# A change to a kernel

A Trainium2 kernel in raw Bass. Each change is traced through the code before it is run; then its result is given, and at the end why.

## The inputs

From the reference program:

~~~python
kernel_name = 'mk_gnn_preln_d1_gnn_r32_7f1e64'
_drawn_inputs = setup_inputs
def setup_inputs(seed: int=0):
    np.random.seed(seed)
    _w = jnp.asarray
    def _rec_inputs():
        import jax
        import jax.numpy as jnp
        _gk = jax.random.key(seed)
        x = -0.0003929 + 0.9999 * jax.random.normal(jax.random.fold_in(_gk, 1), (512, 1024), jnp.float32)
        _s = jax.random.randint(jax.random.fold_in(_gk, 2), (4096,), 0, 512, jnp.int32)
        _d = jax.random.randint(jax.random.fold_in(_gk, 3), (4096,), 0, 512, jnp.int32)
        _loop = jnp.arange(512, dtype=jnp.int32)
        src = jnp.concatenate([_s, _d, _loop])
        dst = jnp.concatenate([_d, _s, _loop])
        _o = jnp.argsort(dst, stable=True)
        src = src[_o]
        dst = dst[_o]
        return (x, src, dst)
    x, src, dst = _rec_inputs()
    def _L0_gnn_setup():
        import jax, jax.numpy as jnp
        import numpy as np
        NH, NO = (128, 384)
        N = NH + NO
        E_HH, E_OO, E_HO = (256, 1280, 512)
        E = E_HH + E_OO + E_HO
        D = 1024
        key = jax.random.key(seed)
        ks = jax.random.split(key, 12)
        w = lambda k, s: jax.random.normal(k, s, jnp.float32) * 0.02
        return {'n_f': jax.random.normal(ks[0], (N, D), jnp.float32), 'W_hh': w(ks[1], (2 * D, D)), 'b_hh': jnp.zeros((D,), jnp.float32), 'W_oo': w(ks[2], (2 * D, D)), 'b_oo': jnp.zeros((D,), jnp.float32), 'W_ho': w(ks[3], (2 * D, D)), 'b_ho': jnp.zeros((D,), jnp.float32), 'W_a': w(ks[4], (D, 1)), 'b_a': jnp.zeros((1,), jnp.float32), 'W_hn': w(ks[5], (2 * D, D)), 'b_hn': jnp.zeros((D,), jnp.float32), 'W_on': w(ks[6], (2 * D, D)), 'b_on': jnp.zeros((D,), jnp.float32), 'edge_src': jax.random.randint(ks[7], (E,), 0, N, jnp.int32), 'edge_dst': jax.random.randint(ks[8], (E,), 0, N, jnp.int32)}
    _L0_gnn_all = _L0_gnn_setup()
    _L0_gnn_in = {k: v for k, v in _L0_gnn_all.items() if k in ('W_hh', 'b_hh', 'W_oo', 'b_oo', 'W_ho', 'b_ho', 'W_a', 'b_a', 'W_hn', 'b_hn', 'W_on', 'b_on')}
    del _L0_gnn_all
    return {'x': x, 'src': src, 'dst': dst, 'L0_gnn_W_hh': _L0_gnn_in['W_hh'], 'L0_gnn_b_hh': _L0_gnn_in['b_hh'], 'L0_gnn_W_oo': _L0_gnn_in['W_oo'], 'L0_gnn_b_oo': _L0_gnn_in['b_oo'], 'L0_gnn_W_ho': _L0_gnn_in['W_ho'], 'L0_gnn_b_ho': _L0_gnn_in['b_ho'], 'L0_gnn_W_a': _L0_gnn_in['W_a'], 'L0_gnn_b_a': _L0_gnn_in['b_a'], 'L0_gnn_W_hn': _L0_gnn_in['W_hn'], 'L0_gnn_b_hn': _L0_gnn_in['b_hn'], 'L0_gnn_W_on': _L0_gnn_in['W_on'], 'L0_gnn_b_on': _L0_gnn_in['b_on']}
def setup_inputs(seed=0):
    import zlib
    import numpy as np
    out = dict(_drawn_inputs(seed))
    spreads = {'L0_gnn_b_hh': (0.0, 2.0),
     'L0_gnn_b_oo': (0.0, 2.0),
     'L0_gnn_b_ho': (0.0, 0.8),
     'L0_gnn_b_hn': (0.0, 0.1),
     'L0_gnn_b_on': (0.0, 0.1)}
    factors = {'L0_gnn_W_hh': 8.0, 'L0_gnn_W_oo': 8.0, 'L0_gnn_W_ho': 6.667, 'L0_gnn_W_a': 6.285}
    for name, (base, spread) in spreads.items():
        noise = np.random.default_rng([zlib.crc32(name.encode()), seed]).standard_normal(out[name].shape)
        drawn = base * np.exp(spread * noise) if base else spread * noise
        out[name] = jnp.asarray(drawn.astype(out[name].dtype))
    for name, factor in factors.items():
        out[name] = (out[name] * factor).astype(out[name].dtype)
    return out
~~~

## The kernel

This version passes the check below. Parts that the changes do not touch are left out, as marked.

~~~python
import concourse.bass as bass
from concourse import mybir
from contextlib import ExitStack
P = 128
N, D = 512, 1024
NB = N // P
KT = D // P
HALF = 512
NHALF = D // HALF
E_HH, E_OO = 256, 1280
E_HO = 8704 - E_HH - E_OO
T_HH, T_OO, T_HO = E_HH // P, E_OO // P, E_HO // P
# ... lines 13 to 39 stand in the diff
    n -= T_HO
    return T_HO + OO_RUNS[n % SLOTS] + n // SLOTS
def build(nc, x, src, dst, w_chunks, biases, w_a, b_a, out):
    f32, f32r, bf16, f16 = mybir.dt.float32, mybir.dt.float32r, mybir.dt.bfloat16, mybir.dt.float16
    i32, i16 = mybir.dt.int32, mybir.dt.int16
    ALU = mybir.AluOpType
    ACT = mybir.ActivationFunctionType
    AX = mybir.AxisListType
    def dram(name, shape):
        return nc.dram_tensor(name, shape, f32, kind="Internal").ap()
    h_dram = dram("h_dram", (N, D))
    node_tab = {"ho": (dram("p_ho", (N, D)), dram("q_ho", (N, D))),
                "oo": (dram("p_oo", (N, D)), dram("q_oo", (N, D)))}
    pair_tab = {k: dram(f"pairs_{k}", (N * N, 1)) for k in ("ho", "oo", "hh")}
    with ExitStack() as ctx:
        def sb(name, shape, dt):
            return ctx.enter_context(nc.sbuf_tensor(name, shape, dt))
        def shared(*specs):
            got = []
            for spec in specs[:-1]:
                with nc.sbuf_tensor(*spec) as t:
                    got.append(t)
            return got + [sb(*specs[-1])]
        def sem(name):
            return ctx.enter_context(nc.semaphore(name))
        h_t = sb("h_t", [P, 2, KT, N], f32r)
        g_raw, raw = shared(("g_raw", [P, RAW, KC, HALF], f32r), ("raw", [P, RAW, KC, HALF], f32))
# ... lines 67 to 86 stand in the diff
        att_hi, att_lo = att_t[:, 1], att_t[:, 0]
        wa = sb("wa", [P, D], f32)
        ba = sb("ba", [P, 1], f32)
        ident = sb("ident", [P, P], f32)
        warm = sb("warm", [P, 1], f32)
        node_row = sb("node_row", [P, N], f16)
        i_src = sb("i_src", [P, T_ALL], i32)
        i_dst = sb("i_dst", [P, T_ALL], i32)
        f_src = sb("f_src", [P, T_ALL], f32)
        step_at = sb("step_at", [P, T_ALL], f32)
        f_dst = sb("f_dst", [P, T_ALL], f32)
        dst_block = sb("dst_block", [P, 2, T_ALL], i32)
        dst_at = sb("dst_at", [P, 2, T_ALL], f32)
# ... lines 100 to 104 left out
        logit_half = sb("logit_half", [P, NHALF, T_HH], f32)
        logit_hh = sb("logit_hh", [P, T_HH], f32)
# ... lines 107 to 111 left out
        edge_p, edge_q = gath[:, 0], gath[:, 1]
        x_sb = gath[:, 0]
        tab_sb = [stage[:, 0], gath[:, 0, 0:2, :].rearrange("p a (b n) -> p (a b) n", n=N), stage[:, 1]]
        att = gath[:, 1, 2:4, :].rearrange("p a (b n) -> p (a b) n", n=N)
        bank = [ctx.enter_context(nc.psum_tensor(f"bank{i}", [P, HALF], f32)) for i in range(8)]
        s_x = [sem(f"x_landed{b}") for b in range(NB)]
        s_idx, s_const, s_bias, s_tabs = sem("indices_landed"), sem("constants_landed"), sem("bias_landed"), sem("pair_tables_cleared")
        s_warm = sem("warm_ready")
# ... lines 120 to 126 stand in the diff
        s_pst, s_qst = sem("p_stored"), sem("q_stored")
        s_steps, s_diff = sem("src_steps_ready"), sem("counts_ready")
        s_one, s_oused, s_cev = sem("onehot_ready"), sem("onehot_used"), sem("counts_evacuated")
        s_prow = [sem(f"p_rows_landed{i}") for i in range(SLOTS)]
        s_qrow = [sem(f"q_rows_landed{i}") for i in range(SLOTS)]
        s_esum, s_logit, s_scat = sem("edge_summed"), sem("logit_ready"), sem("logits_scattered")
        s_node = sem("node_row_ready")
        s_hhlog, s_hhscat = sem("hh_logits_ready"), sem("hh_scattered")
        s_hhev, s_hhhalf = sem("hh_evacuated"), sem("hh_half_logits")
        s_weighed, s_esums = sem("early_exps_weighed"), sem("early_exps_summed")
        s_part = sem("partial_ready")
        s_xre, s_ghi, s_glo = sem("x_reloaded"), sem("g_hi_ready"), sem("g_lo_ready")
        s_tab = [sem(f"table_loaded_{kind}") for kind in pair_tab]
        s_peak, s_exp, s_att, s_attr = sem("peak_ready"), sem("exp_ready"), sem("att_ready"), sem("att_transposed")
        s_athi, s_atlo = sem("att_hi"), sem("att_lo")
        s_fin, s_out, s_stored = sem("product_ready"), sem("out_ready"), sem("out_stored")
        s_dve = sem("vector_step")
# ... lines 144 to 147 left out
        def _(sp):
            for b in range(NB):
                sp.dma_start(x_sb[:, b], x[b * P:(b + 1) * P, :]).then_inc(s_x[b], 16)
            for c in range(2):
                sp.dma_start(raw[:, c], w_chunks[c]).then_inc(s_raw[c], 16)
# ... lines 153 to 156 left out
            for c in range(2, RAW):
                sp.dma_start(raw[:, c], w_chunks[c]).then_inc(s_raw[c], 16)
            sp.dma_start(wa[:, :], w_a.to_broadcast((P, D))).then_inc(s_const, 16)
            sp.dma_start(ba[:, :], b_a.to_broadcast((P, 1))).then_inc(s_const, 16)
            for n in range(2):
                sp.dma_start(bias[:, n], biases[n:n + 1, :].to_broadcast((P, D))).then_inc(s_bias, 16)
            sp.wait_ge(s_h, NB)
            sp.dma_start(blocks(h_dram), h_sb[:, :, :]).then_inc(s_hd, 16)
# ... lines 165 to 168 left out
            for c in range(RAW, CHUNKS):
                sp.wait_ge(s_wused, c - RAW + 1)
                sp.dma_start(raw[:, c % RAW], w_chunks[c]).then_inc(s_raw[c % RAW], 16)
            for n in range(NB * NHALF):
                b, half = ORDER[n // NHALF], n % NHALF
                sp.wait_ge(s_out, n + 1)
                sp.dma_start(out[b * P:(b + 1) * P, half * HALF:(half + 1) * HALF],
                             partial[:, b, half * HALF:(half + 1) * HALF]).then_inc(s_stored, 16)
            sp.wait_ge(s_stored, 16 * NB * NHALF)
        @block.scalar
        def _(act):
# ... lines 180 to 183 left out
                nc.scalar.activation(rstd[:, 1, b:b + 1], rstd[:, 0, b:b + 1], ACT.Sqrt).then_inc(s_std, 1)
            for b in range(NB):
                if b % 2 == 0:
                    std(b)
                    std(b + 1)
                act.wait_ge(s_norm, b // 2 + 1)
                nc.scalar.activation(h_sb[:, b], x_sb[:, b], ACT.Relu, bias=rstd[:, 3, b:b + 1],
                                     scale=rstd[:, 2, b:b + 1]).then_inc(s_h, 1)
# ... lines 192 to 201 stand in the diff
                    nc.scalar.activation(h_t[:, 0, k], bank[k][:, :], ACT.Copy).then_inc(s_thi, 1)
            split_hi(0, (0,))
            transposed_hi(0)
            split_hi(0, (1,))
            transposed_hi(KT // 2)
            act.sem_inc(s_qev, 1)
            def store_half(tab, half, side):
                act.dma_start(blocks(tab)[:, :, half * HALF:(half + 1) * HALF], stage[:, side]
                              ).then_inc((s_pst, s_qst)[side], 16)
            def store_p(n, kind):
                act.wait_ge(s_pev, n + 2)
                store_half(node_tab[kind][0], n % 2, 0)
            def evacuate_q(n, kind):
                act.wait_ge(s_wused, 4 * (n + 1))
                if n:
                    act.wait_ge(s_qst, 16 * n)
# ... lines 218 to 221 left out
                i.then_inc(s_qev, 1)
                act.wait_ge(s_qev, n + 2)
                store_half(node_tab[kind][1], n % 2, 1)
            for c in range(1, 4):
                split_hi(c)
            store_p(0, "ho")
            split_hi(4)
            evacuate_q(0, "ho")
            split_hi(5)
            split_hi(6)
            split_hi(7)
            store_p(1, "ho")
# ... lines 234 to 286 stand in the diff
            for c in range(28, 36):
                split_hi(c)
            def g_hi(q):
                act.wait_ge(s_wused, PH_G + 2 * q + 2)
                if q == 1:
                    act.wait_ge(s_part, 2)
                for b in range(NB):
                    i = nc.scalar.activation(g_split[q][0][:, b], bank[4 * (q % 2) + b][:, :], ACT.Copy)
                i.then_inc(s_ghi, 1)
            def exps(kind, ready, bias_at, order=range(NB)):
                act.wait_ge(s_peak, ready)
                for b in order:
                    nc.scalar.activation(tab_sb[kind][:, b], tab_sb[kind][:, b], ACT.Exp,
                                         bias=peak[:, bias_at, b:b + 1]).then_inc(s_exp, 1)
# ... lines 301 to 313 left out
            act.wait_ge(s_wused, CHUNKS)
            for half in range(NHALF):
                act.dma_start(x_again[:, half], blocks(x)[:, :, half * HALF:(half + 1) * HALF]).then_inc(s_xre, 16)
            for n, b in enumerate(ORDER):
                act.wait_ge(s_attr, n + 1)
                nc.scalar.activation(att_hi[:, b], bank[b][:, :], ACT.Copy).then_inc(s_athi, 1)
        @block.vector
        def _(dve):
            steps = [0]
            def step(i):
                steps[0] += 1
                i.then_inc(s_dve, 1)
                dve.wait_ge(s_dve, steps[0])
            def variance(b):
# ... lines 328 to 332 left out
                nc.vector.tensor_scalar(rstd[:, 0, b:b + 1], mv[:, b, 1:2], EPS, None, ALU.add).then_inc(s_var, 1)
            for b in range(0, NB, 2):
# ... lines 335 to 337 left out
                dve.wait_ge(s_std, b + 2)
                var, half, r = (rstd[:, n, pair] for n in range(3))
                step(nc.vector.reciprocal(r, half))
                step(nc.vector.tensor_tensor(half, r, r, ALU.mult))
                step(nc.vector.tensor_tensor(half, half, var, ALU.mult))
                step(nc.vector.tensor_scalar(half, half, -0.5, 1.5, ALU.mult, ALU.add))
                step(nc.vector.tensor_tensor(r, r, half, ALU.mult))
                nc.vector.scalar_tensor_tensor(out=rstd[:, 3, pair], in0=mv[:, pair, 0], scalar=-1.0, in1=r,
# ... lines 346 to 355 stand in the diff
                    dve.wait_ge(s_thi, k + 1)
                    nc.vector.tensor_tensor(h_t[:, 1, k], bank[k][:, :], h_t[:, 0, k].bitcast(f32), ALU.subtract
                                            ).then_inc(s_tlo, 1)
            split_lo(0, (0,))
            transposed_lo(0)
            dve.sem_inc(s_pev, 1)
            split_lo(0, (1,))
            transposed_lo(KT // 2)
            split_lo(1)
# ... lines 365 to 382 left out
            nc.vector.scalar_tensor_tensor(out=pair_hh[:, :], in0=f_dst[:, T_NODE:T_ALL], scalar=float(N),
                                           in1=f_src[:, T_NODE:T_ALL], op0=ALU.mult, op1=ALU.add).then_inc(s_index, 1)
            def evacuate_p(n, half, slot):
                dve.wait_ge(s_wused, 4 * n + 2)
# ... lines 387 to 390 left out
            def edges(n):
                slot, at = n % SLOTS, column(n)
                dve.wait_ge(s_prow[slot], 16 * (n // SLOTS) + 16)
                dve.wait_ge(s_qrow[slot], 16 * (n // SLOTS) + 16)
                p, q = edge_p[:, slot], edge_q[:, slot]
                for cols in (slice(0, HALF), slice(HALF, D)):
                    i = nc.vector.tensor_tensor(p[:, cols], p[:, cols], q[:, cols], ALU.add)
                i.then_inc(s_esum, 1)
                dve.wait_ge(s_esum, n + 1)
                nc.vector.scalar_tensor_tensor(out=p, in0=p, scalar=0.0, in1=wa[:, :], op0=ALU.max, op1=ALU.mult,
                                               accum_out=logit[:, at:at + 1]).then_inc(s_logit, 1)
            split_lo(2)
            split_lo(3)
            dve.wait_ge(s_bias, 32)
            dve.wait_ge(s_tabs, 48)
            evacuate_p(0, 0, 0)
            for c in range(4, 7):
                split_lo(c)
            dve.wait_ge(s_const, 32)
            split_lo(7)
# ... lines 411 to 522 stand in the diff
                    dve.wait_ge(s_wused, PH_TOP + 4 * half + 4)
                    for b in range(NB):
                        i = nc.vector.tensor_tensor(partial[:, b, half * HALF:(half + 1) * HALF], bank[4 * half + b][:, :],
                                                    bias[:, min(b, 1), half * HALF:(half + 1) * HALF], ALU.add)
                    i.then_inc(s_part, 1)
            def g_lo(q):
                dve.wait_ge(s_ghi, q + 1)
                if q in (1, 2):
                    dve.wait_ge(s_wused, CHUNKS - 5 + 2 * q)
                for b in range(NB):
                    i = nc.vector.tensor_tensor(g_split[q][1][:, b], bank[4 * (q % 2) + b][:, :],
# ... lines 534 to 536 left out
            def early_peak(kind, to):
                dve.wait_ge(s_tab[kind], 16)
                return nc.vector.tensor_reduce(to, tab_sb[kind], AX.X, ALU.max)
            for j in range(7):
# ... lines 541 to 547 left out
                if j == PEAK_HO:
# ... lines 549 to 551 left out
                    nc.vector.tensor_scalar(bias1, m, -1.0, ba[:, 0:1], ALU.mult, ALU.add).then_inc(s_peak, 1)
# ... lines 553 to 564 left out
            nc.vector.tensor_scalar(bias2, pk_hh, -1.0, ba[:, 0:1], ALU.mult, ALU.add).then_inc(s_peak, 1)
# ... lines 566 to 571 left out
            for n, b in enumerate(ORDER):
# ... lines 573 to 575 left out
                nc.vector.scalar_tensor_tensor(out=att[:, b], in0=tab_sb[0][:, b], scalar=drop_exp[:, b:b + 1],
                                               in1=tab_sb[1][:, b], op0=ALU.mult, op1=ALU.add,
                                               accum_out=den[:, 0, b:b + 1]).then_inc(s_att, 1)
# ... lines 579 to 583 left out
            step(nc.vector.reciprocal(den[:, 1], den[:, 0]))
            dve.wait_ge(s_xre, 32)
            for n in range(NB * NHALF):
                b, half = ORDER[n // NHALF], n % NHALF
                cols = slice(half * HALF, (half + 1) * HALF)
                dve.wait_ge(s_fin, n + 1)
                step(nc.vector.scalar_tensor_tensor(out=partial[:, b, cols], in0=bank[(4 + n) % 8][:, :],
                                                    scalar=den[:, 1, b:b + 1], in1=partial[:, b, cols],
                                                    op0=ALU.mult, op1=ALU.add))
                nc.vector.scalar_tensor_tensor(out=partial[:, b, cols], in0=partial[:, b, cols], scalar=0.0,
                                               in1=x_again[:, half, b], op0=ALU.max, op1=ALU.add).then_inc(s_out, 1)
# ... lines 595 to 603 stand in the diff
                for k in range(KT):
                    i = nc.tensor.transpose(bank[k][:, b * P:(b + 1) * P], h_sb[:, b, k * P:(k + 1) * P], ident[:, :])
                    if b == NB - 1:
# ... lines 607 to 613 stand in the diff
                        pe.wait_ge(s_pev, 1 + body + i)
# ... lines 615 to 621 stand in the diff
                        if j < 2 and base == PH_HO:
                            pe.wait_ge(s_tlo, max(kk + 1, KT // 2))
                        for b in range(NB):
                            m = products(bank[4 * (j // 2) + b][:, :], h_t[:, 0, kk, b * P:(b + 1) * P],
                                         h_t[:, 1, kk, b * P:(b + 1) * P], base + 4 * i + j, k, kk == 0, kk == KT - 1)
# ... lines 627 to 642 stand in the diff
                        side, kk = divmod(2 * k + j, KT)
                        for e in range(T_HH):
                            i = nc.tensor.transpose(bank[k][:, (2 * j + e) * P:(2 * j + e + 1) * P],
                                                    hh_rows[:, 2 * side + e, kk * P:(kk + 1) * P], ident[:, :])
                    i.then_inc(s_tr, 1)
            pe.wait_ge(s_pev, 3)
            pe.wait_ge(s_hh_rows, 64)
# ... lines 650 to 678 stand in the diff
                        for b in (range(0, 1) if j % 2 == 0 else range(1, NB)):
                            m = products(bank[4 * half + b][:, :], h_t[:, 0, kk, b * P:(b + 1) * P],
                                         h_t[:, 1, kk, b * P:(b + 1) * P], PH_TOP + 4 * half + j, k, kk == 0, kk == KT - 1)
                    m.then_inc(s_wused, 1)
            for q in range(4):
                if q < 2:
                    pe.wait_ge(s_part, q + 1)
                else:
                    pe.wait_ge(s_glo, q - 1)
                for j in range(2):
                    for k in range(KC):
                        weights(PH_G + 2 * q + j, k)
                        kk = KC * j + k
# ... lines 692 to 694 left out
                    m.then_inc(s_wused, 1)
# ... lines 696 to 702 left out
            for n in range(NB * NHALF):
                b, half = ORDER[n // NHALF], n % NHALF
                g_parts = g_split[half if b else 2 + half]
                pe.wait_ge(s_atlo, n // NHALF + 1 if n < 4 else NB)
                for a in range(NB):
                    hi, lo = att_hi[:, b, a * P:(a + 1) * P], att_lo[:, b, a * P:(a + 1) * P]
                    to = bank[(4 + n) % 8][:, :]
# ... lines 710 to 714 left out
        def _(pool):
            nc.gpsimd.memset(warm[:, :], 1.0).then_inc(s_warm, 1)
            nc.gpsimd.memset(stage[:, 0], EMPTY).then_inc(s_empty, 1)
# ... lines 718 to 721 left out
            nc.gpsimd.affine_select(out=ident[:, :], in_=ident[:, :], compare_op=ALU.not_equal, fill=1.0, base=0,
                                    pattern=[[-1, P]], channel_multiplier=1).then_inc(s_iota, 1)
            pool.wait_ge(s_index, 1)
            pool.wait_ge(s_hd, 16)
            pool.wait_ge(s_tr, KT)
# ... lines 727 to 732 left out
            def load_table(kind):
                name = ("ho", "oo", "hh")[kind]
                pool.dma_start(tab_sb[kind], pair_tab[name].rearrange("(b p n) o -> p b (n o)", p=P, n=N)
                               ).then_inc(s_tab[kind], 16)
            def p_rows(n):
                kind, slot, at = "ho" if n < T_HO else "oo", n % SLOTS, column(n)
# ... lines 739 to 741 left out
            def q_rows(n):
                kind, slot, at = "ho" if n < T_HO else "oo", n % SLOTS, column(n)
                nc.gpsimd.indirect_dma_start(edge_q[:, slot], None, node_tab[kind][1][:, :],
                                             bass.IndirectOffsetOnAxis(ap=q_index[:, at:at + 1], axis=0),
                                             bounds_check=N - 1, oob_is_err=False).then_inc(s_qrow[slot], 16)
            def scatter(n):
                kind, at = "ho" if n < T_HO else "oo", column(n)
                nc.gpsimd.indirect_dma_start(pair_tab[kind][:, :], bass.IndirectOffsetOnAxis(ap=cell[:, at:at + 1], axis=0),
                                             logit[:, at:at + 1], None).then_inc(s_scat, 16)
            pool.wait_ge(s_tabs, 48)
            pool.wait_ge(s_norm, 2)
            pool.wait_ge(s_pst, 32)
            for n in range(SLOTS):
                p_rows(n)
            pool.wait_ge(s_qst, 32)
            for n in range(SLOTS):
                q_rows(n)
            for n in range(SLOTS, T_NODE + SLOTS):
                if n == T_HO:
                    pool.wait_ge(s_pst, 64)
                    pool.wait_ge(s_qst, 64)
                if n == HH_AT:
                    pool.wait_ge(s_hhlog, 1)
                    for e in range(T_HH):
                        if e:
                            pool.wait_ge(s_hhscat, 16 * e)
                        nc.gpsimd.indirect_dma_start(pair_tab["hh"][:, :],
# ... lines 769 to 782 stand in the diff
                    load_table(0)
            pool.wait_ge(s_scat, 16 * T_NODE)
            load_table(1)
            pool.wait_ge(s_weighed, 1)
            for b in ORDER:
                nc.gpsimd.tensor_tensor(tab_sb[0][:, b], tab_sb[0][:, b], tab_sb[2][:, b], ALU.add).then_inc(s_esums, 1)
def kernel(x, src, dst, L0_gnn_W_hh, L0_gnn_b_hh, L0_gnn_W_oo, L0_gnn_b_oo, L0_gnn_W_ho, L0_gnn_b_ho,
# ... lines 790 to 796 left out
    order = [chunks(w, 0, 4, half) for w in (L0_gnn_W_ho, L0_gnn_W_oo, L0_gnn_W_hh) for half in range(NHALF)]
# ... lines 798 to 812 left out
~~~

## The check

Each version is built for the chip and then run in the instruction-level simulator with its race detector on. The run must end, and the outputs must be finite and agree with the reference within bounds. A version can fail by a data race, a semaphore race, a deadlock, NaN or inf, wrong values, a read of memory that it has not written, or a refusal by the build. The simulator fills memory that was never written with NaN and refuses most reads of bytes that still belong to an earlier tile. The race detector takes semaphore waits and drains, with what follows from them, as order. Queue order serves between TensorE's matmuls and transposes, except in the row-tile case below; on another engine it does not order a compute instruction's write after an earlier compute instruction's read, whatever the distance. It also counts as data races, when nothing orders them, two engines on one PSUM bank and 32-partition quadrant, reads included; two matmuls from different row tiles of one tiling mode into one bank and quadrant; and two Pool instructions in which different Q7 cores both read or both write the same 16 partitions, the cores being counted from each operand's start partition. A wait on an engine's compute instruction covers its earlier compute instructions. Most reads of SBUF or PSUM bytes last written under another tensor's name are refused, padding included.

## Change 1, to the kernel above

~~~diff
--- before.py
+++ after.py
@@ -13,27 +13,36 @@
 T_ALL = T_HO + T_OO + T_HH
 T_NODE = T_HO + T_OO
 KC = 4
-GROUPS = (0, T_HO // 4, T_HO // 2, T_NODE // 2, T_ALL // 2)
 PH_HO, PH_OO, PH_HH, PH_TOP, PH_G = 0, 8, 16, 24, 32
+PARTS = (tuple(range(T_HO // 2)), tuple(range(T_HO, T_NODE)), tuple(range(T_HO // 2, T_HO)), tuple(range(T_NODE, T_ALL)))
+PART_BANKS = (2, 6, 2, 6)
+PART_ENDS = (14, 19, 33, 34)
+COUNTED = sum(PARTS, ())
+HOTS = 8
+STEPS = 3
 CHUNKS = 40
 RAW = 4
 SPLIT = 3
-TILES_COUNT = 7
 TILES_OO = [2, 2, 3, 2, 2, 3, 2, 3]
-TILES_HH = [1, 1, 1, 1, 2, 1, 1, 1]
-TILES_TOP = [1, 1, 1, 1, 2, 1, 1, 1]
-TILES_G = [3, 3, 2, 3, 3, 2, 3]
+TILES_HH = [2, 2, 3, 2, 2, 3, 2, 3]
+TILES_TOP = [1, 1, 1, 2, 1, 1, 1, 2]
+TILES_G = [3, 2, 3, 2, 3, 2, 3]
+HOTS_HH = [4, 4, 4, 5, 4, 5, 0, 0]
 PEAK_HH, PEAK_HO = 5, 6
 ORDER = (1, 2, 3, 0)
 SLOTS = 5
 HO_RUNS = (0, 12, 23, 34, 45)
 OO_RUNS = (0, 2, 4, 6, 8)
-HH_AT = 52
+HH_AT = 46
 UNCHANGED = 1024.0
 PACK = 4096
 EMPTY = -3.0e38
 TINY = 1.0e-30
 EPS = 1e-5
+def order(c):
+    return c if c < PH_HH else c - (PH_TOP - PH_HH)
+def chunk_at(i):
+    return i if i < PH_HH else i + (PH_TOP - PH_HH)
 def column(n):
     if n < T_HO:
         return HO_RUNS[n % SLOTS] + n // SLOTS
@@ -67,20 +76,18 @@
         x_again, w_hi = shared(("x_again", [P, NHALF, NB, HALF], f32), ("w_hi", [P, SPLIT, KC, HALF], f32r))
         w_lo = g_raw
         gath = sb("gath", [P, 2, SLOTS, D], f32)
-        feat_hi, partial = shared(("feat_hi", [P, 2 * KT, E_HH], f32r), ("partial", [P, NB, D], f32))
-        feat_lo, g_on_left, hh_rows, h_sb = shared(("feat_lo", [P, 2 * KT, E_HH], f32r),
-                                                   ("g_on_left", [P, 2, NB, HALF], f32r),
-                                                   ("hh_rows", [P, 2 * T_HH, D], f32), ("h_sb", [P, NB, D], f32))
-        count_buf, att_t, stage = shared(("count_buf", [P, 2, NB, 2, N], bf16), ("att_t", [P, 2, NB, N], f32r),
-                                         ("stage", [P, 2, NB, HALF], f32))
-        rows = count_buf[:, 0].rearrange("p b s n -> p (b s n)")
-        row_src = rows[:, 0:4 * N].rearrange("p (g j n) -> p g j n", g=2, j=2)
-        row_dst = rows[:, 4 * N:6 * N].rearrange("p (g j m) -> p g j m", g=2, j=2)
-        step_sums = count_buf[:, 1].rearrange("p b s n -> p (b s n)").bitcast(i32).rearrange(
-            "p (k b n) -> p k b n", k=2, b=2)
+        feat, partial = shared(("feat", [P, 2 * KT, E_HH], f32), ("partial", [P, NB, D], f32))
+        count_rows, g_on_left, hh_rows, h_sb = shared(("count_rows", [P, NB, 4, N], bf16),
+                                                      ("g_on_left", [P, 2, NB, HALF], f32r),
+                                                      ("hh_rows", [P, 2 * T_HH, D], f32), ("h_sb", [P, NB, D], f32))
+        sums_buf, att_t, stage = shared(("sums_buf", [P, 2, 2, 2, N], i32), ("att_t", [P, 2, NB, N], f32r),
+                                        ("stage", [P, 2, NB, HALF], f32))
+        rows = count_rows.rearrange("p b s n -> p (b s n)")
+        row_src = rows[:, 0:2 * STEPS * N].rearrange("p (g j n) -> p g j n", g=STEPS, j=2)
+        row_dst = rows[:, 8 * N - 2 * HOTS * P:8 * N + 2 * HOTS * P].rearrange("p (g j m) -> p g j m", g=HOTS, j=2)
+        step_sums = sums_buf[:, 1]
         counts = sb("counts", [P, 3, NB, N], i16)
-        steps_a, steps_b = (counts[:, n].rearrange("p b n -> p (b n)").bitcast(i32).rearrange("p (b n) -> p b n", b=2)
-                            for n in (1, 2))
+        pair_steps = counts[:, 2].rearrange("p b n -> p (b n)").bitcast(i32).rearrange("p (b n) -> p b n", b=2)
         g_on_right, bias = shared(("g_on_right", [P, NB, HALF], f32r), ("bias", [P, 2, D], f32))
         g_split = [(g_on_left[:, 0], g_on_left[:, 1]), (g_on_right[:, :], g_raw[:, 0]), (g_raw[:, 1], g_raw[:, 2]),
                    (h_t[:, 0, 0:NB], h_t[:, 0, NB:2 * NB])]
@@ -120,7 +127,7 @@
         s_empty, s_iota, s_index = sem("empty_ready"), sem("iota_ready"), sem("index_ready")
         s_var, s_std, s_norm, s_h = sem("variance_ready"), sem("std_ready"), sem("norm_ready"), sem("h_ready")
         s_hd, s_hh_rows = sem("h_stored"), sem("hh_rows_landed")
-        s_tr, s_thi, s_tlo = sem("transposed"), sem("transposed_hi"), sem("transposed_lo")
+        s_tr, s_thi, s_tlo, s_feat = sem("transposed"), sem("transposed_hi"), sem("transposed_lo"), sem("features_ready")
         s_raw = [sem(f"raw_landed{i}") for i in range(RAW)]
         s_whi, s_wlo, s_wused = sem("weights_hi"), sem("weights_lo"), sem("weights_used")
         s_pev, s_qev = sem("p_evacuated"), sem("q_evacuated")
@@ -192,10 +199,10 @@
             def split_hi(c, parts=(0, 1)):
                 act.wait_ge(s_raw[c % RAW], 16 * (c // RAW + 1))
                 if c >= SPLIT:
-                    act.wait_ge(s_wused, c - SPLIT + 1)
+                    act.wait_ge(s_wused, chunk_at(order(c) - SPLIT) + 1)
                 for n in parts:
                     k = slice(n * KC // 2, (n + 1) * KC // 2)
-                    nc.scalar.activation(w_hi[:, c % SPLIT, k], raw[:, c % RAW, k], ACT.Copy).then_inc(s_whi, 1)
+                    nc.scalar.activation(w_hi[:, order(c) % SPLIT, k], raw[:, c % RAW, k], ACT.Copy).then_inc(s_whi, 1)
             def transposed_hi(first):
                 for k in range(first, first + KT // 2):
                     act.wait_ge(s_tr, k + 1)
@@ -234,53 +241,53 @@
             act.dma_start(bias[:, 0], biases[2:3, :].to_broadcast((P, D))).then_inc(s_bias, 16)
             split_hi(8)
             def src_steps(g):
-                if g >= 2:
-                    act.wait_ge(s_oused, g - 1)
+                if g >= STEPS:
+                    act.wait_ge(s_oused, g - STEPS + 1)
                 for j in range(2):
-                    t = 2 * g + j
-                    i = nc.scalar.activation(row_src[:, g % 2, j], node_row[:, :], ACT.Sign, bias=step_at[:, t:t + 1])
+                    t = COUNTED[2 * g + j]
+                    i = nc.scalar.activation(row_src[:, g % STEPS, j], node_row[:, :], ACT.Sign, bias=step_at[:, t:t + 1])
                 i.then_inc(s_steps, 1)
             def evacuate_sums(n):
-                act.wait_ge(s_oused, GROUPS[n + 1])
+                act.wait_ge(s_oused, PART_ENDS[n])
                 if n >= 2:
-                    act.wait_ge(s_diff, 1)
+                    act.wait_ge(s_diff, n - 1)
                 for b in range(2):
-                    i = nc.scalar.activation(step_sums[:, n % 2, b], bank[2 * n + b][:, :], ACT.Copy)
+                    i = nc.scalar.activation(step_sums[:, n % 2, b], bank[PART_BANKS[n] + b][:, :], ACT.Copy)
                 i.then_inc(s_cev, 1)
-            def feature_hi(first):
+            def features(first):
                 for k in range(first, first + KT // 2):
                     act.wait_ge(s_tr, KT + k + 1)
-                    nc.scalar.activation(feat_hi[:, 2 * k:2 * k + 2].rearrange("p k e -> p (k e)"), bank[k][:, :],
-                                         ACT.Copy).then_inc(s_thi, 1)
+                    nc.scalar.activation(feat[:, 2 * k:2 * k + 2].rearrange("p k e -> p (k e)"), bank[k][:, :],
+                                         ACT.Copy).then_inc(s_feat, 1)
             act.wait_ge(s_index, 1)
             act.wait_ge(s_iota, 1)
-            act.wait_ge(s_pst, 32)
-            src_steps(0)
-            src_steps(1)
+            features(0)
             evacuate_q(1, "ho")
-            feature_hi(0)
-            feature_hi(KT // 2)
+            features(KT // 2)
             split_hi(9)
             split_hi(10)
-            for g in range(2, GROUPS[1]):
+            for g in range(STEPS):
                 src_steps(g)
-            act.wait_ge(s_qst, 32)
-            evacuate_sums(0)
-            for g in range(GROUPS[1], GROUPS[4]):
-                src_steps(g)
-                if g == GROUPS[2] + 1:
-                    evacuate_sums(1)
-            evacuate_sums(2)
-            evacuate_sums(3)
             for n in (2, 3):
                 split_hi(4 * n + 3)
                 store_p(n, "oo")
-                split_hi(4 * n + 4)
-                split_hi(4 * n + 5)
+                if n == 2:
+                    split_hi(4 * n + 4)
+                    split_hi(4 * n + 5)
                 evacuate_q(n, "oo")
-                split_hi(4 * n + 6)
-            for c in range(19, 28):
+                if n == 2:
+                    split_hi(4 * n + 6)
+            act.wait_ge(s_qst, 64)
+            for g in range(STEPS, T_ALL // 2):
+                src_steps(g)
+                for n in range(3):
+                    if g == PART_ENDS[n] + 1:
+                        evacuate_sums(n)
+            evacuate_sums(2)
+            for c in range(24, 27):
                 split_hi(c)
+            evacuate_sums(3)
+            split_hi(27)
             act.wait_ge(s_hhlog, 1)
             for n in range(2):
                 act.dma_start(bias[:, n], biases[3 + n:4 + n, :].to_broadcast((P, D))).then_inc(s_bias, 16)
@@ -346,10 +353,10 @@
                                                op0=ALU.mult, op1=ALU.mult).then_inc(s_norm, 1)
             def split_lo(c, parts=(0, 1)):
                 for n in parts:
-                    dve.wait_ge(s_whi, 2 * c + (n + 1))
+                    dve.wait_ge(s_whi, 2 * order(c) + (n + 1))
                     for k in range(n * KC // 2, (n + 1) * KC // 2):
                         i = nc.vector.tensor_tensor(w_lo[:, c % RAW, k], raw[:, c % RAW, k],
-                                                    w_hi[:, c % SPLIT, k].bitcast(f32), ALU.subtract)
+                                                    w_hi[:, order(c) % SPLIT, k].bitcast(f32), ALU.subtract)
                     i.then_inc(s_wlo, 1)
             def transposed_lo(first):
                 for k in range(first, first + KT // 2):
@@ -411,112 +418,93 @@
             dve.wait_ge(s_pst, 16)
             evacuate_p(1, 1, 0)
             split_lo(8)
-            dve.wait_ge(s_iota, 1)
-            dve.wait_ge(s_pst, 32)
-            def feature_lo(first):
-                for k in range(first, first + KT // 2):
-                    dve.wait_ge(s_thi, KT + k + 1)
-                    hi, lo = (t[:, 2 * k:2 * k + 2].rearrange("p k e -> p (k e)") for t in (feat_hi, feat_lo))
-                    dve.wait_ge(s_tr, 2 * KT)
-                    nc.vector.tensor_tensor(lo, bank[k][:, :], hi.bitcast(f32), ALU.subtract).then_inc(s_tlo, 1)
             def one_hot(g):
-                if g >= 2:
-                    dve.wait_ge(s_oused, g - 1)
+                if g >= HOTS:
+                    dve.wait_ge(s_oused, g - HOTS + 1)
                 for j in range(2):
-                    t = 2 * g + j
-                    i = nc.vector.tensor_scalar(row_dst[:, g % 2, j], node_row[:, 0:2 * P], dst_at[:, 0, t:t + 1],
+                    t = COUNTED[2 * g + j]
+                    i = nc.vector.tensor_scalar(row_dst[:, g % HOTS, j], node_row[:, 0:2 * P], dst_at[:, 0, t:t + 1],
                                                 dst_at[:, 1, t:t + 1], ALU.is_equal, ALU.mult)
                 i.then_inc(s_one, 1)
-            one_hot(0)
-            one_hot(1)
-            def difference(to, n):
+            def halves(of):
+                return of.rearrange("p b n -> p (b n)").bitcast(i16).rearrange("p (b n h) -> p b n h", b=2, h=2)[:, :, :, 0]
+            def unpack(n, kind, pairs, spare, again):
                 dve.wait_ge(s_cev, n + 1)
                 sums = step_sums[:, n % 2]
-                nc.vector.tensor_tensor(to[:, :, 1:N], sums[:, :, 1:N], sums[:, :, 0:N - 1], ALU.subtract)
+                nc.vector.tensor_tensor(pairs[:, :, 1:N], sums[:, :, 1:N], sums[:, :, 0:N - 1], ALU.subtract)
                 for b in range(2):
-                    i = nc.vector.tensor_tensor(to[:, b, 0:1], sums[:, b, 0:1], sums[:, b, N - 1:N], ALU.add)
+                    i = nc.vector.tensor_tensor(pairs[:, b, 0:1], sums[:, b, 0:1], sums[:, b, N - 1:N], ALU.add)
                 step(i)
-            def upper(to, of):
-                return nc.vector.tensor_scalar(to, of, 13, None, ALU.logical_shift_right)
-            def lower(to, of):
-                of = of.rearrange("p b n -> p (b n)").bitcast(i16).rearrange("p (b n h) -> p b n h", b=2, h=2)[:, :, :, 0]
-                return nc.vector.tensor_scalar(of if to is None else to, of, 2 * PACK - 1, None, ALU.bitwise_and)
-            def halves(of):
-                return of.rearrange("p b n -> p (b n)").bitcast(i16).rearrange("p (b n h) -> p b n h", b=2, h=2)[:, :, :, 0]
-            def double(to, of):
-                return nc.vector.tensor_scalar(to, of, 2.0, None, ALU.mult)
-            def counts_ho():
-                difference(steps_a, 0)
-                difference(steps_b, 1)
-                upper(step_sums[:, 0], steps_a)
-                step(upper(step_sums[:, 1], steps_b))
-                nc.vector.tensor_tensor(step_sums[:, 0], step_sums[:, 0], step_sums[:, 1], ALU.add)
-                lower(None, steps_a)
-                step(lower(None, steps_b))
-                nc.vector.tensor_tensor(counts[:, 0, 0:NB:2], halves(steps_a), halves(steps_b), ALU.add)
-                step(double(counts[:, 0, 1:NB:2], step_sums[:, 0]))
-            def counts_oo():
-                difference(steps_b, 2)
-                lower(counts[:, 1, 0:NB:2], steps_b)
-                step(upper(step_sums[:, 0], steps_b))
-                step(double(counts[:, 1, 1:NB:2], step_sums[:, 0]))
-            def counts_hh():
-                difference(step_sums[:, 0], 3)
-                lower(counts[:, 2, 0:NB:2], step_sums[:, 0])
-                step(upper(step_sums[:, 1], step_sums[:, 0]))
-                double(counts[:, 2, 1:NB:2], step_sums[:, 1]).then_inc(s_diff, 1)
-            feature_lo(0)
-            feature_lo(KT // 2)
-            one_hot(2)
-            one_hot(3)
-            split_lo(9)
-            for n in range(TILES_COUNT):
-                for g in range(4 + 5 * n, min(9 + 5 * n, GROUPS[4])):
+                step(nc.vector.tensor_scalar(spare, pairs, 13, None, ALU.logical_shift_right))
+                low, high = counts[:, kind, 0:NB:2], counts[:, kind, 1:NB:2]
+                if again:
+                    step(nc.vector.tensor_scalar(halves(pairs), halves(pairs), 2 * PACK - 1, None, ALU.bitwise_and))
+                    nc.vector.tensor_tensor(low, low, halves(pairs), ALU.add)
+                    i = nc.vector.scalar_tensor_tensor(out=high, in0=spare, scalar=2.0, in1=high, op0=ALU.mult, op1=ALU.add)
+                else:
+                    nc.vector.tensor_scalar(low, halves(pairs), 2 * PACK - 1, None, ALU.bitwise_and)
+                    i = nc.vector.tensor_scalar(high, spare, 2.0, None, ALU.mult)
+                step(i)
+                dve.sem_inc(s_diff, 1)
+            hots = [0]
+            def one_hots(n):
+                for g in range(hots[0], min(hots[0] + n, T_ALL // 2)):
                     one_hot(g)
-                edges(n)
-            counts_ho()
-            dve.sem_inc(s_diff, 1)
-            counts_oo()
-            counts_hh()
-            done = [TILES_COUNT]
+                hots[0] += n
+            done = [0]
             def tiles(n):
                 for t in range(done[0], done[0] + n):
                     edges(t)
                 done[0] += n
+            dve.wait_ge(s_iota, 1)
+            dve.wait_ge(s_tr, 2 * KT)
+            one_hots(HOTS)
+            split_lo(9)
             for j in range(8):
                 tiles(TILES_OO[j])
-                split_lo(10 + j)
+                if j < 6:
+                    split_lo(10 + j)
                 if j in (1, 5):
                     half = j // 4
                     dve.wait_ge(s_pst, 32 + 16 * half)
-                    dve.wait_ge(s_oused, GROUPS[4])
                     evacuate_p(2 + half, half, 1)
-            for half in range(NHALF):
-                for j in range(4):
-                    c = 18 + 4 * half + j
-                    tiles(TILES_HH[4 * half + j])
-                    split_lo(c)
-                    if j == 3:
-                        dve.wait_ge(s_bias, 48)
-                        dve.wait_ge(s_pst, 64)
-                        dve.wait_ge(s_qst, 64)
-                        dve.wait_ge(s_wused, PH_HH + 4 * half + 4)
-                        for e in range(T_HH):
-                            i = nc.vector.tensor_tensor(stage[:, 0, e], bank[4 * half + e][:, :],
-                                                        bias[:, 0, half * HALF:(half + 1) * HALF], ALU.add)
-                        i.then_inc(s_hhev, 1)
-                        dve.wait_ge(s_hhev, half + 1)
-                        for e in range(T_HH):
-                            i = nc.vector.scalar_tensor_tensor(out=stage[:, 1, e], in0=stage[:, 0, e], scalar=0.0,
-                                                               in1=wa[:, half * HALF:(half + 1) * HALF],
-                                                               op0=ALU.max, op1=ALU.mult,
-                                                               accum_out=logit_half[:, half, e:e + 1])
-                        i.then_inc(s_hhhalf, 1)
-                        dve.wait_ge(s_hhhalf, half + 1)
-            nc.vector.tensor_tensor(logit_hh[:, :], logit_half[:, 0], logit_half[:, 1], ALU.add).then_inc(s_hhlog, 1)
+            hh_edges = bias[:, 1].rearrange("p (e n) -> p e n", n=HALF)
+            def weigh_hh(half):
+                dve.wait_ge(s_bias, 48)
+                dve.wait_ge(s_wused, PH_HH + 4 * half + 4)
+                for e in range(T_HH):
+                    i = nc.vector.tensor_tensor(hh_edges[:, e], bank[4 * half + e][:, :],
+                                                bias[:, 0, half * HALF:(half + 1) * HALF], ALU.add)
+                i.then_inc(s_hhev, 1)
+                dve.wait_ge(s_hhev, half + 1)
+                for e in range(T_HH):
+                    i = nc.vector.scalar_tensor_tensor(out=hh_edges[:, e], in0=hh_edges[:, e], scalar=0.0,
+                                                       in1=wa[:, half * HALF:(half + 1) * HALF],
+                                                       op0=ALU.max, op1=ALU.mult,
+                                                       accum_out=logit_half[:, half, e:e + 1])
+                i.then_inc(s_hhhalf, 1)
+                dve.wait_ge(s_hhhalf, half + 1)
             for j in range(8):
+                tiles(TILES_HH[j])
+                one_hots(HOTS_HH[j])
+                if j == 4:
+                    weigh_hh(0)
+                    unpack(0, 0, pair_steps, step_sums[:, 0], False)
+                if j == 5:
+                    unpack(1, 1, pair_steps, step_sums[:, 1], False)
+                if j >= 6:
+                    split_lo(18 + j)
+            for j in range(8):
+                if j == 0:
+                    weigh_hh(1)
+                    nc.vector.tensor_tensor(logit_hh[:, :], logit_half[:, 0], logit_half[:, 1], ALU.add
+                                            ).then_inc(s_hhlog, 1)
                 tiles(TILES_TOP[j])
                 split_lo(26 + j)
+                if j == 1:
+                    unpack(2, 0, pair_steps, step_sums[:, 0], True)
+                if j == 2:
+                    unpack(3, 2, step_sums[:, 0], step_sums[:, 1], False)
                 if j in (3, 7):
                     half = j // 4
                     dve.wait_ge(s_bias, 80)
@@ -595,9 +583,10 @@
         @block.tensor
         def _(pe):
             def products(to, hi, lo, c, k, first, last):
-                nc.tensor.matmul(to, hi, w_hi[:, c % SPLIT, k], start=first, stop=False)
-                nc.tensor.matmul(to, hi, w_lo[:, c % RAW, k], start=False, stop=False)
-                return nc.tensor.matmul(to, lo, w_hi[:, c % SPLIT, k], start=False, stop=last)
+                w_high, w_low = w_hi[:, order(c) % SPLIT, k], w_lo[:, c % RAW, k]
+                nc.tensor.matmul(to, hi, w_high, start=first, stop=False)
+                nc.tensor.matmul(to, hi, w_low, start=False, stop=False)
+                return nc.tensor.matmul(to, lo, w_high, start=False, stop=last)
             pe.wait_ge(s_iota, 1)
             for b in range(NB):
                 pe.wait_ge(s_h, b + 1)
@@ -607,7 +596,7 @@
                         i.then_inc(s_tr, 1)
             def weights(chunk, k):
                 if k % (KC // 2) == 0:
-                    pe.wait_ge(s_wlo, 2 * chunk + (k // (KC // 2) + 1))
+                    pe.wait_ge(s_wlo, 2 * order(chunk) + (k // (KC // 2) + 1))
             def node_products(base, body, i):
                 for j in range(4):
                     if j == 0:
@@ -615,7 +604,7 @@
                     if j == 2:
                         pe.wait_ge(s_qev, 1 + body + i)
                         if base == PH_OO:
-                            pe.wait_ge(s_cev, 4)
+                            pe.wait_ge(s_feat, KT)
                     for k in range(KC):
                         kk = KC * (j % 2) + k
                         weights(base + 4 * i + j, k)
@@ -627,16 +616,22 @@
                     m.then_inc(s_wused, 1)
             for half in range(NHALF):
                 node_products(PH_HO, 0, half)
-            def count_groups(n):
-                for g in range(GROUPS[n], GROUPS[n + 1]):
-                    pe.wait_ge(s_one, g + 1)
-                    pe.wait_ge(s_steps, g + 1)
-                    for j in range(2):
-                        for b in range(2):
-                            i = nc.tensor.matmul(bank[2 * n + b][:, :], row_dst[:, g % 2, j, b * P:(b + 1) * P],
-                                                 row_src[:, g % 2, j], start=g + j == GROUPS[n],
-                                                 stop=g + j == GROUPS[n + 1])
-                    i.then_inc(s_oused, 1)
+            counted = [0]
+            def count_group():
+                g = counted[0]
+                counted[0] += 1
+                part = next(n for n in range(4) if g < PART_ENDS[n])
+                first = PART_ENDS[part - 1] if part else 0
+                if g == first and part >= 2:
+                    pe.wait_ge(s_cev, part - 1)
+                pe.wait_ge(s_one, g + 1)
+                pe.wait_ge(s_steps, g + 1)
+                for j in range(2):
+                    for b in range(2):
+                        i = nc.tensor.matmul(bank[PART_BANKS[part] + b][:, :], row_dst[:, g % HOTS, j, b * P:(b + 1) * P],
+                                             row_src[:, g % STEPS, j], start=(g, j) == (first, 0),
+                                             stop=(g, j) == (PART_ENDS[part] - 1, 1))
+                i.then_inc(s_oused, 1)
             def transpose_rows(first):
                 for k in range(first, first + KT // 2):
                     for j in range(2):
@@ -650,29 +645,34 @@
             transpose_rows(0)
             pe.wait_ge(s_qev, 3)
             transpose_rows(KT // 2)
-            pe.wait_ge(s_tlo, KT + KT // 2)
-            count_groups(0)
-            count_groups(1)
-            pe.wait_ge(s_tlo, 2 * KT)
-            count_groups(2)
-            count_groups(3)
-            pe.wait_ge(s_cev, 2)
+            pe.wait_ge(s_feat, KT // 2)
             for half in range(NHALF):
                 node_products(PH_OO, 2, half)
             pe.wait_ge(s_pev, 5)
-            pe.wait_ge(s_qev, 5)
             for half in range(NHALF):
                 for j in range(4):
+                    c = PH_HH + 4 * half + j
+                    pe.wait_ge(s_raw[c % RAW], 16 * (c // RAW + 1))
                     for k in range(KC):
-                        weights(PH_HH + 4 * half + j, k)
                         kk = KC * j + k
                         for e in range(T_HH):
-                            m = products(bank[4 * half + e][:, :], feat_hi[:, kk, e * P:(e + 1) * P],
-                                         feat_lo[:, kk, e * P:(e + 1) * P], PH_HH + 4 * half + j, k, kk == 0, kk == 2 * KT - 1)
-                    m.then_inc(s_wused, 1)
+                            m = nc.tensor.matmul(bank[4 * half + e][:, :], feat[:, kk, e * P:(e + 1) * P],
+                                                 raw[:, c % RAW, k], start=kk == 0, stop=kk == 2 * KT - 1)
+                        if k == KC - 1:
+                            m.then_inc(s_wused, 1)
+                        if half == 0 and kk == 0:
+                            pe.wait_ge(s_qev, 5)
+                        else:
+                            count_group()
+                        if half and kk in (3, 7, 11):
+                            count_group()
             for half in range(NHALF):
                 pe.wait_ge(s_hhev, half + 1)
+                if half:
+                    pe.wait_ge(s_cev, 4)
                 for j in range(4):
+                    if half == 0 and j == 1:
+                        pe.wait_ge(s_cev, 3)
                     for k in range(KC):
                         weights(PH_TOP + 4 * half + j, k)
                         kk = KC * (j // 2) + k
@@ -769,14 +769,15 @@
                                                      bass.IndirectOffsetOnAxis(ap=pair_hh[:, e:e + 1], axis=0),
                                                      logit_hh[:, e:e + 1], None).then_inc(s_hhscat, 16)
                 pool.wait_ge(s_logit, n - SLOTS + 1)
+                if n > SLOTS:
+                    pool.wait_ge(s_scat, 16 * (n - SLOTS))
+                scatter(n - SLOTS)
                 if n < T_NODE:
                     p_rows(n)
                     q_rows(n)
-                if n > SLOTS:
-                    pool.wait_ge(s_scat, 16 * (n - SLOTS))
-                scatter(n - SLOTS)
                 if n == HH_AT + 1:
                     pool.wait_ge(s_hhscat, 16 * T_HH)
+                    pool.wait_ge(s_diff, 4)
                     load_table(2)
                 if n == T_HO + SLOTS:
                     pool.wait_ge(s_scat, 16 * T_HO)
~~~

### Trace

1. The diff, in order.
   - Constants: `PARTS`, `PART_BANKS`, `PART_ENDS`, `HOTS = 8`, `STEPS = 3`, new `TILES_*` and `HOTS_HH`, `HH_AT = 46`, and `order`/`chunk_at`, which skip chunks 16..23.
   - Buffers: `feat` (f32) replaces `feat_hi`/`feat_lo`. `count_rows` holds `row_src` and `row_dst`. `sums_buf` shares with `stage`. `pair_steps` lies in `counts[:, 2]`.
   - Semaphore: `s_feat` is new.
   - ACT: `split_hi` indexed by `order`, `src_steps` in a ring of 3, `evacuate_sums` by part, `features`, a new sequence.
   - DVE: `split_lo` by `order`, `one_hot` in a ring of 8, `unpack`, `weigh_hh` with scratch in `bias[:, 1]`, edges and splits regrouped.
   - PE: `products` and `weights` by `order`, fp32 hh products read from `raw`, `count_group` woven between them, new `s_cev` and `s_hhev` waits.
   - Pool: the scatter goes before the next gathers, and `s_diff` >= 4 gates `load_table(2)`.

2. Counts. T_HO = 56, T_OO = 10, T_HH = 2, T_ALL = 68. The parts hold 28, 10, 28 and 2 tiles, which is 14, 5, 14 and 1 groups, so `PART_ENDS` = 14, 19, 33, 34 is right. PE visits 32 (half, kk) places. The first calls no group, and three places in half 1 call a second one: 31 + 3 = 34. `HOTS_HH` sums to 26, and 8 + 26 = 34.

3. Are the new views disjoint? `count_rows` has 4*4*512 = 8192 bf16 elements per partition. `row_src` is `rows[:, 0:2 * STEPS * N]` = 0:3072, with slots at 0, 1024 and 2048, each 1024 long. `row_dst` is `rows[:, 8 * N - 2 * HOTS * P:8 * N + 2 * HOTS * P]` = 4096-2048 : 4096+2048 = 2048:6144, eight slots of 512. Its size agrees with g=8, j=2, m=256. But `row_src` slot 2 covers 2048..3071, `row_dst` slot 0 covers 2048..2559 and slot 1 covers 2560..3071. These bytes coincide.

4. Does a wait keep the coinciding slots apart? On DVE, `one_hots(HOTS)` follows `dve.wait_ge(s_iota, 1)` and `dve.wait_ge(s_tr, 2 * KT)`. For g = 0 and 1 `one_hot` has no `s_oused` wait, and writes 2048..3071. On ACT, `for g in range(STEPS): src_steps(g)` reaches g = 2, where `if g >= STEPS` is false, and writes 2048..3071.

5. Could an earlier ACT wait imply that DVE finished one_hot(0)? ACT before src_steps(2) has `features(KT // 2)` (s_tr 16), `split_hi(9)` and `split_hi(10)`. The latter waits `s_wused` >= chunk_at(7)+1 = 8 and the landing of chunk 10, which needs `s_wused` >= 7. Those come from chunk 7, whose split_lo(7) precedes the one-hots. DVE's next increment after the one-hots that others need is split_lo(9), and no ACT wait there depends on it. In the other direction DVE's one-hots wait only on `s_tr` and `s_iota`, neither raised by src_steps. The two writes are unordered on every schedule. The Trainium skill's overview says engines run in parallel and synchronize only through semaphores, so nothing else closes this.

6. What follows from it in the data? PE's group 0 reads `row_dst[:, 0]` after `s_one` >= 1 and `s_steps` >= 1, while src_steps(2) may still be writing those bytes: a second race. Later, one_hot(8) waits `s_oused` >= 1 only, then writes slot 0, though PE's group 2 may not have read `row_src` slot 2. The Sign values and scaled one-hots would spoil each other, so counts would be wrong as well.

7. Is the weight ring sound? order(24) = 16, and split_hi(24) waits `s_wused` >= 14. order(27) = 19 leads to chunk_at(16) = 24 and a wait of 25, which is chunk 24 used. ACT splits 0..15, then 24 on, as DVE does, so the thresholds of `2 * order(c)` meet the increments. The hh matmuls read `raw` under its own name after `s_raw`, and both operands are f32. `s_wused` is raised on each chunk's last matmul before that slot is reloaded.

8. PSUM banks. The hh products use 0,1 then 4,5; the counts use 2,3 and 6,7. Group 19 waits `s_cev` >= 1 and group 33 waits 2. TOP half 0 writes bank 0 at j = 0, and banks 1..3 at j = 1 after `s_cev` >= 3. TOP half 1 waits `s_hhev` 2 and `s_cev` 4. Every reuse of a count or hh bank has a wait.

9. Deadlock. evacuate_sums(2) needs 33 groups and `s_diff` 1. DVE's last one-hots need `s_oused` 26, and PE can reach 29 on those made by j = 4. evacuate_sums(3) needs `s_diff` 2, set at DVE's j = 5 without needing chunk 27. Pool at n = 46 needs `s_hhlog`, raised after 38 edges, with rows up to 45 issued. `s_diff` 4 follows edge 40. No cycle appears.

10. Scratch bytes. `step_sums` is `sums_buf[:, 1]`, the bytes of `stage[:, 1]`. ACT writes it after `act.wait_ge(s_qst, 64)`, and load_table(2) waits `s_diff` 4. `hh_edges` overwrites `bias[:, 1]` after `s_wused` >= 20, and that hangs on PE's `s_pev` >= 5, so the last evacuate_p is covered. The refill of bias waits `s_hhlog`.

11. Edges total 19 + 19 + 10 + 18 = 66 = T_NODE. The old lists gave 63, so three edges stand in left-out lines; how those treat a remainder is not visible.

12. Weighing. The overlap in `count_rows` is certain by arithmetic, and its two first writers, ACT's src_steps(2) and DVE's one_hot(0) and one_hot(1), have no order between them. It is met before the counts reach any output, so the forecast is a data race ahead of wrong values. The remaining places look ordered in the printed lines.

Verdict before the run: it fails with a data race (chance of passing: 4 in 100).

### Result

The version failed with a data race.

~~~text
RaceCondition: Single-core race (core 0)
WRITE(count_rows) without proper synchronization with prior op WRITE(count_rows) which is DVE instruction #104, but this WRITE is only synchronized with DVE instructions through #99.
Prior Instruction I-725 : DVE TensorScalarPtr wait:S[transposed]>=16 out=[dt.bfloat16@count_rows_set+2048:[[8192, 128], [1, 256]]] in=[dt.float16@node_row_set:[[512, 128], [1, 256]], dt.float32@dst_at_set:[[136, 128], [1, 1]], dt.float32@dst_at_set+68:[[136, 128], [1, 1]]] op0=AluOpType.is_equal reverse0=False op1=AluOpType.mult reverse1=False apply_transpose=False is_tensor_scalar_addr=False is_scalar_tensor_tensor=False is_tensor_tensor_scan=False negate_second_output=False 
Current Instruction I-287 : ACT Activation out=[dt.bfloat16@count_rows_set+2048:[[8192, 128], [1, 512]]] in=[dt.float16@node_row_set:[[512, 128], [1, 512]], dt.float32@step_at_set+4:[[68, 128], [1, 1]], 1, 0] func=ActivationFunctionType.Sign 
~~~

## Trying a fix

Step 3 found this. The message's DVE `out` and ACT `out` both start at `count_rows_set+2048`: 256 elements of `row_dst` slot 0 and 512 of `row_src` slot 2, with `step_at_set+4` marking group 2. `row_dst` needs 4096 elements clear of 0:3072; starting at `8 * N` supplies them within 8192.

~~~diff
--- before.py
+++ after.py
@@ -85,5 +85,5 @@
         rows = count_rows.rearrange("p b s n -> p (b s n)")
         row_src = rows[:, 0:2 * STEPS * N].rearrange("p (g j n) -> p g j n", g=STEPS, j=2)
-        row_dst = rows[:, 8 * N - 2 * HOTS * P:8 * N + 2 * HOTS * P].rearrange("p (g j m) -> p g j m", g=HOTS, j=2)
+        row_dst = rows[:, 8 * N:8 * N + 4 * HOTS * P].rearrange("p (g j m) -> p g j m", g=HOTS, j=2)
         step_sums = sums_buf[:, 1]
         counts = sb("counts", [P, 3, NB, N], i16)
~~~

`row_dst` now covers 4096..8191 and `row_src` 0..3071, so the two rings share no byte and each keeps its own `s_oused` wait. The view ends exactly at the 8192 elements of `count_rows`. The upper half also held `hh_rows`, but both writers wait for 16 transposes first, and `g_on_left` is filled only after the counting. A second fault in the count scratch or in left-out lines remains the main risk. Chance of passing: 88 in 100.

The patched version passed the check.

The run confirms that moving `row_dst` to 4096:8192 removes the race and that the simulator finds no second fault behind it; the patched version was not run on a chip. The patch cures the fault: it separates the bytes of the two rings and adds no wait. Nothing of the change is given up, since `HOTS = 8` and `STEPS = 3` stay.

## Why change 1 failed

The deciding rule is that engines run in parallel and only semaphores order them; the Trainium skill's architecture page calls unsynced access to the same memory a real hazard. Before the change, disjoint ranges protected these lines: `row_src` took 0:2048 and `row_dst` 2048:3072. A chip would likely be harmed too (not run).

The trace in hindsight. The forecast was right, and steps 3 to 5 decided it. Two side remarks are false, one in step 1 and one in step 6. Step 1 lists the `s_hhev` wait of the tensor engine as new, but `pe.wait_ge(s_hhev, half + 1)` is an unchanged line of the diff, and only the `s_cev` waits beside it are added; nothing in the verdict rests on it. Recounting confirms 34 groups, 26 later one-hots, 29 made by j = 4, and 66 edges against 63 before. Step 6 says that `src_steps(2)` may still be writing when PE's group 0 reads `row_dst[:, 0]`, but those two are ordered: PE first finishes `node_products(PH_OO, 2, half)`, whose `s_wlo` waits need `split_lo(11)` to `split_lo(15)`, and these need `split_hi(11)` to `split_hi(15)`, which ACT issues after `src_steps(2)`. The values that group 0 reads could still be spoiled. The other race in step 6, between `one_hot(8)` and PE's group 2, is real in the printed lines; the run stopped before showing it, and the patched version lacks the overlap behind it. The patched version keeps the weight ring, PSUM bank and deadlock lines of steps 7 to 9, so the pass settles those doubts for the simulator. Step 11 places three earlier edges in left-out lines, which is an inference.

To carry over. When a change resizes rings carved from one buffer, compute each view's start and end in elements and compare the ranges. Where they overlap, check that all conflicting accesses are ordered across engines, both on the first trips, which skip the reuse wait, and on later ones, whose reuse wait counts only their own ring.
